# Compressed interaction network over gathered embeddings with a dense tower

A Trainium2 kernel in raw Bass, and a series of changes to it. Each change is traced through the code, then its result is given.

The kernel scores a batch in tiles of 128 rows, two periods per tile, each period covering eight embedding columns. The gpsimd queue gathers embeddings, splits them into three bf16 parts and sums layer outputs, except tile 0's split and the last sum, which the vector queue does, while the tensor and scalar queues spread the fields, form layer 0 from squared sums of fields, and run the tower. For layers 1 and 2, sixteen field rows per period are broadcast by the sync queue into `rows`; the vector queue multiplies each by `x1` or `x2` into a `prod` ring of four slots, and the tensor queue contracts the slot. In the last two periods `help` on gpsimd forms seven of these products instead. Each product has a number, its row for the first four and from `step_no` after them, and `s_prod`, `s_helped` and `s_used` count products formed and consumed, while `s_rows`, `s_x1`, `s_x2` and `s_x3` order loads and layer outputs.

## The inputs

The reference program's inputs, by name, type and shape:

~~~text
dense_ctx: float32 [1024, 16]
ids: int32 [1024, 32]
tbl_0: float32 [1250, 16]
tbl_1: float32 [125000, 16]
tbl_2: float32 [1000, 16]
tbl_3: float32 [125000, 16]
tbl_4: float32 [1000, 16]
tbl_5: float32 [12500, 16]
tbl_6: float32 [1250, 16]
tbl_7: float32 [1000, 16]
tbl_8: float32 [1000, 16]
tbl_9: float32 [125000, 16]
tbl_10: float32 [1000, 16]
tbl_11: float32 [1000, 16]
tbl_12: float32 [1250, 16]
tbl_13: float32 [125000, 16]
tbl_14: float32 [1000, 16]
tbl_15: float32 [12500, 16]
tbl_16: float32 [125000, 16]
tbl_17: float32 [1000, 16]
tbl_18: float32 [1250, 16]
tbl_19: float32 [125000, 16]
tbl_20: float32 [12500, 16]
tbl_21: float32 [1000, 16]
tbl_22: float32 [1250, 16]
tbl_23: float32 [12500, 16]
tbl_24: float32 [12500, 16]
tbl_25: float32 [125000, 16]
tbl_26: float32 [1000, 16]
tbl_27: float32 [1000, 16]
tbl_28: float32 [1000, 16]
tbl_29: float32 [1250, 16]
tbl_30: float32 [12500, 16]
tbl_31: float32 [12500, 16]
W_top1: float32 [208, 512]
b_top1: float32 [512]
W_top2: float32 [512, 256]
b_top2: float32 [256]
W_top3: float32 [256, 1]
L0_rec_W0: float32 [32, 32, 64]
L0_rec_W1: float32 [32, 64, 64]
L0_rec_W2: float32 [32, 64, 64]
~~~

## The kernel

This version passes the check below.

~~~python
import concourse.bass as bass
from concourse import mybir
from contextlib import ExitStack
def cin_tower_kernel(nc, dense_ctx, ids, tables, w_top1, b_top1, w_top2, b_top2, w_top3,
                     w_cin0, w_cin1, w_cin2, y_out):
    fp32, bf16, i32 = mybir.dt.float32, mybir.dt.bfloat16, mybir.dt.int32
    ALU, ACT = mybir.AluOpType, mybir.ActivationFunctionType
    P = 128
    BATCH, FIELDS = ids.shape
    EMB = tables[0].shape[1]
    HID = w_cin1.shape[2]
    CTX = dense_ctx.shape[1]
    TOP1, TOP2 = w_top1.shape[1], w_top2.shape[1]
    BT = P
    TILES = BATCH // BT
    PAR = 2
    HALF = 512
    N = 2 * HALF
    DQ = HALF // BT
    ND = N // BT
    PARTS = 3
    SK = PARTS * FIELDS
    ROWS = FIELDS * HID // P
    ROTS = 5
    RQ = P // FIELDS
    NROT = ROTS * RQ
    SYM = FIELDS - NROT
    DOUBLE = 12
    GROUPS = [(0, 4), (4, 4), (8, 4), (12, 2), (14, 2)]
    AHEAD = 4
    N0, C0 = ROWS - AHEAD, ROWS
    STEPS = 2 * ROWS
    RING = 4
    JOBS = [[] for _ in range(STEPS)]
    JOBS[C0 + 1].append(("stack", 0, 2))
    JOBS[C0 + 3].append(("field", 0, 2))
    ROT_AT = (C0 + 4, C0 + 7, C0 + 10, C0 + 13, STEPS)
    for k, at in enumerate(ROT_AT):
        JOBS[at % STEPS].append(("rot", k, 2 - at // STEPS))
    SUM0 = [[] for _ in range(STEPS)]
    SUM0_AT = (C0 + 6, C0 + 9, C0 + 12, C0 + 15, STEPS + 3)
    for k, at in enumerate(SUM0_AT):
        SUM0[at % STEPS].append((k, 2 - at // STEPS))
    PROLOGUE = [("stack", 0, 0), ("field", 0, 0)] + [("rot", k, 0) for k in range(ROTS)]
    SHARED = PROLOGUE[0:2]
    LATER = [("stack", 0, 1), ("field", 0, 1)]
    FIRST_JOBS = [[job for job in found if job[2] == 2] for found in JOBS]
    FIRST_SUM0 = [[(k, up) for k, up in found if up == 2] for found in SUM0]
    for k in range(ROTS):
        FIRST_JOBS[k].append(("rot", k, 1))
        FIRST_SUM0[2 + k].append((k, 1))
    EARLY = 24
    TOWER_AT = {6: 0, 9: 1, 12: 2, 15: 3}
    PERIODS = TILES * PAR
    def jobs_of(p, s):
        found = FIRST_JOBS[s] if p == 0 else JOBS[s]
        return [(kind, k, up) for kind, k, up in found if p is None or p + up < PERIODS]
    def sums_of(p, s):
        found = FIRST_SUM0[s] if p == 0 else SUM0[s]
        return [(k, up) for k, up in found if p is None or p + up < PERIODS]
    NUMBER = {}
    for kind, k, p in PROLOGUE + LATER:
        NUMBER[kind, k, p] = len(NUMBER)
    for p in range(PERIODS):
        for s in range(STEPS):
            for kind, k, up in jobs_of(p, s):
                NUMBER[kind, k, p + up] = len(NUMBER)
    PER_PERIOD = sum(len(x) for x in JOBS)
    def job_no(kind, k, p):
        return NUMBER[kind, k, p] if isinstance(p, int) else NUMBER[kind, k, 4] + (p - 4) * PER_PERIOD
    def job_buffer(kind, k, par, p):
        return job_no(kind, k, p if isinstance(p, int) else 4 + par) % 2
    def step_no(p, s, last=False):
        return p * STEPS + AHEAD + s - (AHEAD if last and s >= C0 else 0)
    HELP = [(PERIODS - 2, 2, 8), (PERIODS - 2, 2, 13),
            (PERIODS - 1, 1, 6), (PERIODS - 1, 1, 11),
            (PERIODS - 1, 2, 5), (PERIODS - 1, 2, 9), (PERIODS - 1, 2, 13)]
    HELP_STEPS = [step_no(p, t - AHEAD if layer == 1 else C0 + t, p == PERIODS - 1) for p, layer, t in HELP]
    def slot(par, t):
        return par * DOUBLE + t if t < DOUBLE else DOUBLE + t
    def gathered(n):
        return (n * FIELDS - EARLY) * 16
    def wait_for(eng, sem, value):
        if isinstance(value, int) and value <= 0:
            return
        eng.wait_ge(sem, value)
    def helped(n):
        return sum(step <= n for step in HELP_STEPS) if isinstance(n, int) else 0
    with ExitStack() as ctx:
        def sb(name, shape, dt=fp32):
            return ctx.enter_context(nc.sbuf_tensor(name, shape, dt))
        def sem(name):
            return ctx.enter_context(nc.semaphore(name))
        w0 = sb("w0", [P, ROTS, HID])
        w1 = sb("w1", [P, ROWS, HID])
        w2 = sb("w2", [P, ROWS, HID])
        t1a = sb("t1a", [P, TOP1])
        t1b = sb("t1b", [HID + CTX, TOP1])
        t2 = sb("t2", [P, TOP1 // P, TOP2])
        t3 = sb("t3", [P, TOP2 // P])
        b1 = sb("b1", [P, TOP1 // P])
        b2 = sb("b2", [P, TOP2 // P])
        ident = sb("ident", [P, P])
        ident_h = sb("ident_h", [P, P], bf16)
        fold = sb("fold", [SK, FIELDS])
        unit = sb("unit", [SK, 2 * FIELDS], bf16)
        sel_rot = sb("sel_rot", [SK, ROTS, P], bf16)
        row_col = sb("row_col", [FIELDS, 2, HID])
        idx = sb("idx", [P, FIELDS], i32)
        emb = sb("emb", [P, FIELDS * EMB])
        zero = sb("zero", [P, 1])
        parts = sb("parts", [P, PARTS, FIELDS * EMB], bf16)
        dense = sb("dense", [P, CTX])
        stack = [sb(f"stack{n}", [SK, N], bf16) for n in range(2)]
        x3_field = sb("x3_field", [HID + FIELDS, N])
        x3, field = x3_field[0:HID, :], x3_field[HID:HID + FIELDS, :]
        rows = sb("rows", [P, DOUBLE + ROWS, N])
        squares = sb("squares", [P, ROTS, N])
        prod = sb("prod", [P, RING, N])
        x1 = [sb(f"x1{n}", [P, N]) for n in "ab"]
        x2 = sb("x2", [P, N])
        tmp = sb("tmp", [P, HALF + HALF // 2])
        rest = tmp[:, 0:FIELDS * EMB]
        half_sum = sb("half_sum", [P, 3, BT])
        za = sb("za", [P, BT])
        zb = sb("zb", [HID + CTX, BT])
        h1 = sb("h1", [P, TOP1 // P, BT])
        w0_mirror = h1[:, :, :].rearrange("p m b -> p (m b)")[:, 0:ROTS * HID].rearrange("p (t k) -> p t k", k=HID)
        h2 = sb("h2", [P, TOP2 // P, BT])
        yv = sb("yv", [1, BT])
        spread = [ctx.enter_context(nc.psum_tensor(f"spread{i}", [P, N], fp32)) for i in range(2)]
        acc0 = ctx.enter_context(nc.psum_tensor("acc0", [P, HALF], fp32))
        acc1 = [ctx.enter_context(nc.psum_tensor(f"acc1{n}", [P, HALF], fp32)) for n in "ab"]
        acc2 = ctx.enter_context(nc.psum_tensor("acc2", [P, HALF], fp32))
        tower = acc0
        w0_wide = nc.dram_tensor("w0_wide", [FIELDS, 2 * FIELDS, HID], fp32, kind="Internal").ap()
        w0_tall = nc.dram_tensor("w0_tall", [2 * FIELDS, FIELDS, HID], fp32, kind="Internal").ap()
        field_dram = nc.dram_tensor("field_dram", [2, FIELDS, N], fp32, kind="Internal").ap()
        s_wide = sem("s_wide")
        s_w0 = sem("s_w0")
        s_w12 = sem("s_w12")
        s_top = sem("s_top")
        s_idx = sem("s_idx")
        s_dense = sem("s_dense")
        s_ident0 = sem("s_ident0")
        s_ident = sem("s_ident")
        s_const = sem("s_const")
        s_sel = sem("s_sel")
        s_w0sum = sem("s_w0sum")
        s_early = sem("s_early")
        s_gather = sem("s_gather")
        s_first_split = sem("s_first_split")
        s_split = sem("s_split")
        s_add = [sem(f"s_add{n}") for n in range(1, 4)]
        s_parts = sem("s_parts")
        s_spread = sem("s_spread")
        s_copied = sem("s_copied")
        s_taken = sem("s_taken")
        s_prod = sem("s_prod")
        s_helped = sem("s_helped")
        s_field = sem("s_field")
        s_rows = [sem(f"s_rows{g}") for g in range(len(GROUPS))]
        s_first = [sem(f"s_first{t}") for t in range(GROUPS[0][1])]
        s_sum0 = sem("s_sum0")
        s_w0loads = sem("s_w0loads")
        s_used = sem("s_used")
        s_x1 = sem("s_x1")
        s_x2 = sem("s_x2")
        s_x3 = sem("s_x3")
        s_sum1 = sem("s_sum1")
        s_sum2 = sem("s_sum2")
        s_sum3 = sem("s_sum3")
        s_last = sem("s_last")
        s_tower = sem("s_tower")
        s_act = sem("s_act")
        s_y = sem("s_y")
        def wait_products(eng, n):
            eng.wait_ge(s_prod, n + 1 - helped(n))
            wait_for(eng, s_helped, helped(n))
        block = ctx.enter_context(nc.Block())
        @block.sync
        def _(sp):
            def load_tile(i):
                if not (isinstance(i, int) and i == 0):
                    sp.wait_ge(s_gather, gathered(i))
                sp.dma_start(idx[:, :], ids[bass.ts(i, BT), :]).then_inc(s_idx, 16)
            def load_dense(i):
                sp.dma_start(dense[:, :], dense_ctx[bass.ts(i, BT), :]).then_inc(s_dense, 16)
            def store(i):
                sp.wait_ge(s_act, (i + 1) * 4)
                sp.dma_start(y_out[bass.ts(i, BT), :].rearrange("b o -> o b"), yv[:, :]).then_inc(s_y, 16)
                sp.wait_ge(s_y, (i + 1) * 16)
            def field_out(p, par):
                sp.wait_ge(s_copied, job_no("field", 0, p) + 1)
                if isinstance(p, int) and p == 0:
                    sp.wait_ge(s_taken, 2)
                sp.dma_start(field_dram[par, :, :], field[:, :]).then_inc(s_field, 16)
                sp.wait_ge(s_field, (p + 1) * 16)
            def spread_rows(par, t, count, done):
                for c in range(2):
                    src = bass.AP(field_dram.tensor, (par * FIELDS + 2 * t + c) * N,
                                  [[0, HID], [2 * N, count], [1, N]])
                    sp.dma_start(rows[c * HID:(c + 1) * HID, slot(par, t):slot(par, t) + count, :], src).then_inc(done, 16)
            def rows_in(p, par, groups):
                for g in groups:
                    t, count = GROUPS[g]
                    if t >= DOUBLE and not (isinstance(p, int) and p == 0):
                        wait_products(sp, step_no(p - 1, C0 + t + count - 1))
                    spread_rows(par, t, count, s_rows[g])
            load_tile(0)
            sp.dma_start(prod[0:FIELDS, 0:2, :].rearrange("a x y -> a (x y)"),
                         w_cin0.rearrange("a b k -> a (b k)")).then_inc(s_w0loads, 16)
            sp.dma_start(prod[0:FIELDS, 2:4, :].rearrange("b x y -> b (x y)").rearrange("b (a k) -> b a k", k=HID),
                         w_cin0.rearrange("a b k -> b a k")).then_inc(s_w0loads, 16)
            for c in range(2):
                sp.dma_start(w0_wide[:, c * FIELDS:(c + 1) * FIELDS, :], w_cin0).then_inc(s_wide, 16)
                sp.dma_start(w0_tall[c * FIELDS:(c + 1) * FIELDS, :, :], w_cin0).then_inc(s_wide, 16)
            load_dense(0)
            sp.dma_start(w1[:, :, :], w_cin1.rearrange("m h k -> (m h) k").rearrange("(t p) k -> p t k", p=P)).then_inc(s_w12, 16)
            sp.dma_start(w2[:, :, :], w_cin2.rearrange("m h k -> (m h) k").rearrange("(t p) k -> p t k", p=P)).then_inc(s_w12, 16)
            sp.wait_ge(s_wide, 64)
            for q in range(RQ):
                at = slice(q * FIELDS, (q + 1) * FIELDS)
                sp.dma_start(w0[at, :, :], bass.AP(w0_wide.tensor, q * HID, [
                    [(2 * FIELDS + 1) * HID, FIELDS], [RQ * HID, ROTS], [1, HID]])).then_inc(s_w0, 16)
                sp.dma_start(w0_mirror[at, :, :], bass.AP(w0_tall.tensor, q * FIELDS * HID, [
                    [(FIELDS + 1) * HID, FIELDS], [RQ * FIELDS * HID, ROTS], [1, HID]])).then_inc(s_w0, 16)
            sp.dma_start(t1a[:, :], w_top1[0:P, :]).then_inc(s_top, 16)
            sp.dma_start(t1b[:, :], w_top1[P:, :]).then_inc(s_top, 16)
            sp.dma_start(t2[:, :, :], w_top2.rearrange("(t p) n -> p t n", p=P)).then_inc(s_top, 16)
            sp.dma_start(t3[:, :], w_top3.rearrange("(t p) o -> p (t o)", p=P),
                         allow_slow_non_contiguous=True).then_inc(s_top, 16)
            sp.dma_start(b1[:, :], b_top1.rearrange("(t p) -> p t", p=P),
                         allow_slow_non_contiguous=True).then_inc(s_top, 16)
            sp.dma_start(b2[:, :], b_top2.rearrange("(t p) -> p t", p=P),
                         allow_slow_non_contiguous=True).then_inc(s_top, 16)
            load_tile(1)
            field_out(0, 0)
            for t in range(GROUPS[0][1]):
                spread_rows(0, t, 1, s_first[t])
            rows_in(0, 0, (1, 2, 3, 4))
            field_out(1, 1)
            rows_in(1, 1, (0, 1, 2))
            def ahead(p, par, last=False, tile=None):
                if not last:
                    field_out(p + 2, par)
                    rows_in(p + 2, par, (0,))
                rows_in(p + 1, 1 - par, (3, 4))
                if tile is not None:
                    load_tile(tile)
                if not last:
                    rows_in(p + 2, par, (1, 2))
            def turn(i, ids_too=True, first=False, last=False):
                ahead(i * PAR, 0, last)
                if not first:
                    store(i - 1)
                    load_dense(i)
                if not last:
                    ahead(i * PAR + 1, 1, tile=i + 3 if ids_too else None)
            load_tile(2)
            turn(0, first=True)
            with sp.Fori(1, TILES - 3) as i:
                turn(i)
            turn(TILES - 3, ids_too=False)
            turn(TILES - 2, ids_too=False)
            turn(TILES - 1, ids_too=False, last=True)
            store(TILES - 1)
        @block.gpsimd
        def _(pool):
            nc.gpsimd.memset(zero[:, :], 0.0).then_inc(s_ident0, 1)
            zeros = zero[:, :].to_broadcast([P, FIELDS * EMB])
            nc.gpsimd.memset(ident[:, :], 0.0).then_inc(s_ident0, 1)
            pool.wait_ge(s_ident0, 2)
            nc.gpsimd.affine_select(out=ident[:, :], in_=ident[:, :], compare_op=ALU.not_equal, fill=1.0,
                                    base=0, pattern=[[-1, P]], channel_multiplier=1).then_inc(s_ident, 1)
            def gather(i, fields):
                pool.drain()
                for f in fields:
                    pool.indirect_dma_start(
                        out=emb[:, f * EMB:(f + 1) * EMB], out_offset=None, in_=tables[f],
                        in_offset=bass.IndirectOffsetOnAxis(ap=idx[:, f:f + 1], axis=0)
                    ).then_inc(s_early if isinstance(i, int) and i == 0 and f < EARLY else s_gather, 16)
            def split(i):
                pool.drain()
                pool.wait_ge(s_gather, gathered(i + 1))
                pool.wait_ge(s_spread, job_no("stack", 0, (i - 1) * PAR + 1) + 1)
                nc.gpsimd.tensor_tensor(parts[:, 0, :], emb[:, :], zeros, ALU.add).then_inc(s_split, 1)
                pool.wait_ge(s_split, (i - 1) * 3 + 1)
                nc.gpsimd.tensor_tensor(rest[:, :], emb[:, :], parts[:, 0, :], ALU.subtract).then_inc(s_split, 1)
                pool.wait_ge(s_split, (i - 1) * 3 + 2)
                nc.gpsimd.tensor_tensor(parts[:, 1, :], rest[:, :], zeros, ALU.add).then_inc(s_split, 1)
                pool.wait_ge(s_split, (i - 1) * 3 + 3)
                nc.gpsimd.tensor_tensor(parts[:, 2, :], rest[:, :], parts[:, 1, :], ALU.subtract).then_inc(s_parts, 1)
            def sum_d(x, lo, layer, i, par, out, done):
                r = slice(lo, lo + HID)
                q = HALF // 2
                add, base = s_add[layer], i * 5 + 2 * par
                t = tmp
                nc.gpsimd.tensor_tensor(t[r, 0:HALF], x[r, 0:HALF], x[r, HALF:N], ALU.add).then_inc(add, 1)
                pool.wait_ge(add, base + 1)
                nc.gpsimd.tensor_tensor(t[r, HALF:HALF + q], t[r, 0:q], t[r, q:HALF], ALU.add).then_inc(add, 1)
                pool.wait_ge(add, base + 2)
                a, b = t[r, HALF:HALF + BT], t[r, HALF + BT:HALF + q]
                if par == 0:
                    nc.gpsimd.tensor_tensor(half_sum[r, layer, :], a, b, ALU.add).then_inc(done, 1)
                else:
                    nc.gpsimd.tensor_tensor(t[r, 0:BT], a, b, ALU.add).then_inc(add, 1)
                    pool.wait_ge(add, base + 3)
                    nc.gpsimd.tensor_tensor(out, t[r, 0:BT], half_sum[r, layer, :], ALU.add).then_inc(done, 1)
            def sum1(i, par, *also):
                pool.drain()
                for sem_, value in also:
                    pool.wait_ge(sem_, value)
                pool.wait_ge(s_x1, i * PAR + par + 1)
                sum_d(x1[par], 0, 0, i, par, za[0:HID, :], s_sum1)
            def sum2(i, par, *also):
                pool.drain()
                for sem_, value in also:
                    pool.wait_ge(sem_, value)
                pool.wait_ge(s_x2, i * PAR + par + 1)
                sum_d(x2, HID, 1, i, par, za[HID:P, :], s_sum2)
            def sum3(i, par, *also):
                pool.drain()
                for sem_, value in also:
                    pool.wait_ge(sem_, value)
                pool.wait_ge(s_x3, i * PAR + par + 1)
                sum_d(x3, 0, 2, i, par, zb[0:HID, :], s_sum3)
            def help(k):
                p, layer, t = HELP[k]
                x = x1[p % PAR] if layer == 1 else x2
                pool.drain()
                if layer == 1:
                    g = [t >= start for start, _ in GROUPS].count(True) - 1
                    pool.wait_ge(s_rows[g], (p + 1) * 32)
                    pool.wait_ge(s_x1, p + 1)
                else:
                    pool.wait_ge(s_x2, p + 1)
                pool.wait_ge(s_used, HELP_STEPS[k] - RING + 1)
                nc.gpsimd.tensor_tensor(prod[:, t % RING, :], rows[:, slot(p % PAR, t), :], x[:, :],
                                        ALU.mult).then_inc(s_helped, 1)
            def turn(i, more=True, last=False):
                sum3(i - 1, 1)
                if not last:
                    split(i + 1)
                sum1(i, 0)
                rest_of_turn(i, more, last)
            def rest_of_turn(i, more=True, last=False):
                if more:
                    sum2(i, 0, (s_idx, (i + 3) * 16))
                    gather(i + 2, range(0, FIELDS // 2))
                else:
                    sum2(i, 0)
                if last:
                    sum1(i, 1)
                    for k in range(3):
                        help(k)
                    sum3(i, 0)
                    help(3)
                else:
                    sum3(i, 0)
                    sum1(i, 1)
                if more:
                    gather(i + 2, range(FIELDS // 2, FIELDS))
                sum2(i, 1)
                if last:
                    for k in range(4, len(HELP)):
                        help(k)
            pool.wait_ge(s_idx, 16)
            gather(0, range(FIELDS))
            pool.wait_ge(s_idx, 32)
            pool.wait_ge(s_parts, 1)
            gather(1, range(FIELDS))
            sum1(0, 0)
            split(1)
            rest_of_turn(0)
            with pool.Fori(1, TILES - 2) as i:
                turn(i)
            turn(TILES - 2, more=False)
            turn(TILES - 1, more=False, last=True)
        @block.vector
        def _(dve):
            dve.wait_ge(s_ident, 1)
            nc.vector.tensor_copy(ident_h[:, :], ident[:, :])
            nc.vector.tensor_tensor(fold[:, :], ident[0:SK, 0:FIELDS], ident[0:SK, FIELDS:2 * FIELDS],
                                    ALU.add).then_inc(s_const, 1)
            dve.wait_ge(s_const, 1)
            for c in range(2):
                nc.vector.tensor_tensor(unit[:, c * FIELDS:(c + 1) * FIELDS], fold[:, :],
                                        ident[0:SK, 2 * FIELDS:3 * FIELDS], ALU.add).then_inc(s_const, 1)
            dve.wait_ge(s_const, 3)
            for j in range(NROT):
                nc.vector.tensor_tensor(sel_rot[:, j // RQ, (j % RQ) * FIELDS:(j % RQ + 1) * FIELDS],
                                        unit[:, 0:FIELDS], unit[:, j:j + FIELDS], ALU.add).then_inc(s_sel, 1)
            dve.wait_ge(s_w0, 2 * RQ * 16)
            for q in range(RQ):
                at = slice(q * FIELDS, (q + 1) * FIELDS)
                ts = [t for t in range(ROTS) if 1 <= t * RQ + q <= SYM]
                span = slice(ts[0], ts[-1] + 1)
                last = nc.vector.tensor_tensor(w0[at, span, :], w0[at, span, :], w0_mirror[at, span, :], ALU.add)
            last.then_inc(s_const, 1)
            dve.wait_ge(s_w0loads, 32)
            for c in range(2):
                nc.vector.tensor_reduce(row_col[:, c, :], prod[0:FIELDS, 2 * c:2 * c + 2, :]
                                        .rearrange("a x y -> a (x y)").rearrange("a (b k) -> a k b", k=HID),
                                        mybir.AxisListType.X, ALU.add).then_inc(s_const, 1)
            dve.wait_ge(s_const, 6)
            nc.vector.tensor_scalar(w0[:, :, :], w0[:, :, :], 0.5, None, ALU.mult).then_inc(s_const, 1)
            nc.vector.tensor_tensor(row_col[:, 0, :], row_col[:, 0, :], row_col[:, 1, :], ALU.add).then_inc(s_const, 1)
            dve.wait_ge(s_const, 8)
            nc.vector.scalar_tensor_tensor(out=w0[0:FIELDS, 0, :], in0=row_col[:, 0, :], scalar=-0.125,
                                           in1=w0[0:FIELDS, 0, :], op0=ALU.mult, op1=ALU.add).then_inc(s_w0sum, 1)
            def outer(p, par, layer, t, n):
                if layer == 1:
                    if isinstance(p, int) and p == 0 and t < GROUPS[0][1]:
                        dve.wait_ge(s_first[t], 32)
                    else:
                        for g, (start, _) in enumerate(GROUPS):
                            if t == start:
                                dve.wait_ge(s_rows[g], (p + 1 if g > 0 else p) * 32)
                if layer == 1 and t == 0:
                    dve.wait_ge(s_x1, p + 1)
                if layer == 2 and t == 0:
                    dve.wait_ge(s_x2, p + 1)
                if isinstance(n, int) and n in HELP_STEPS:
                    return
                wait_for(dve, s_used, n - RING + 1)
                nc.vector.tensor_tensor(prod[:, t % RING, :], rows[:, slot(par, t), :],
                                        x1[par][:, :] if layer == 1 else x2[:, :], ALU.mult).then_inc(s_prod, 1)
            def period(i, par, last=False):
                p = i * PAR + par
                for t in range(AHEAD, ROWS):
                    outer(p, par, 1, t, step_no(p, t - AHEAD))
                if not last:
                    for t in range(AHEAD):
                        outer(p + 1, 1 - par, 1, t, step_no(p, N0 + t))
                for t in range(ROWS):
                    outer(p, par, 2, t, step_no(p, C0 + t, last))
            dve.wait_ge(s_early, EARLY * 16)
            for step, cols in enumerate((slice(0, EARLY * EMB), slice(EARLY * EMB, FIELDS * EMB))):
                if step == 1:
                    dve.wait_ge(s_gather, gathered(1))
                left = x2[:, cols]
                nc.vector.tensor_copy(parts[:, 0, cols], emb[:, cols]).then_inc(s_first_split, 1)
                dve.wait_ge(s_first_split, step * 3 + 1)
                nc.vector.tensor_tensor(left, emb[:, cols], parts[:, 0, cols], ALU.subtract).then_inc(s_first_split, 1)
                dve.wait_ge(s_first_split, step * 3 + 2)
                nc.vector.tensor_copy(parts[:, 1, cols], left).then_inc(s_first_split, 1)
                dve.wait_ge(s_first_split, step * 3 + 3)
                last = nc.vector.tensor_tensor(parts[:, 2, cols], left, parts[:, 1, cols], ALU.subtract)
            last.then_inc(s_parts, 1)
            for n, (kind, k, p) in enumerate(SHARED):
                got, cols = spread[n % 2], slice(HALF, N)
                dve.wait_ge(s_spread, n + 1)
                if kind == "stack":
                    done = nc.vector.tensor_copy(stack[p][:, cols], got[0:SK, cols])
                else:
                    done = nc.vector.tensor_copy(field[:, cols], got[0:FIELDS, cols])
                done.then_inc(s_taken, 1)
            for t in range(AHEAD):
                outer(0, 0, 1, t, t)
            period(0, 0)
            period(0, 1)
            with dve.Fori(1, TILES - 1) as i:
                period(i, 0)
                period(i, 1)
            period(TILES - 1, 0)
            period(TILES - 1, 1, last=True)
            last_sum = squares[0:HID, 0, 0:BT]
            dve.wait_ge(s_x3, PERIODS)
            nc.vector.tensor_reduce(last_sum, x3.rearrange("k (d b) -> k b d", b=BT),
                                    mybir.AxisListType.X, ALU.add).then_inc(s_last, 1)
            dve.wait_ge(s_last, 1)
            dve.wait_ge(s_sum3, PERIODS - 1)
            nc.vector.tensor_tensor(zb[0:HID, :], last_sum, half_sum[0:HID, 2, :], ALU.add).then_inc(s_sum3, 1)
        @block.tensor
        def _(pe):
            def job(kind, k, p, par):
                n = job_no(kind, k, p)
                taken = job_no("stack", 0, p) + 1 if kind == "field" else n - 1
                wait_for(pe, s_copied, taken)
                if isinstance(p, int) and (kind, k, p) in PROLOGUE + LATER:
                    wait_for(pe, s_taken, min(taken, len(SHARED)))
                out = spread[job_buffer(kind, k, par, p)]
                if kind == "stack":
                    lhs = parts[:, :, :].rearrange("b s (m d) -> b s m d", d=EMB)
                    for d in range(ND):
                        last = nc.tensor.matmul(out[0:SK, d * BT:(d + 1) * BT], lhs[:, :, :, par * ND + d],
                                                ident_h[:, :], start=True, stop=True)
                else:
                    sel = unit[:, 0:FIELDS] if kind == "field" else sel_rot[:, k, :]
                    m = FIELDS if kind == "field" else P
                    for c in range(2):
                        cols = slice(c * HALF, (c + 1) * HALF)
                        last = nc.tensor.matmul(out[0:m, cols], sel, stack[par][:, cols], start=True, stop=True)
                last.then_inc(s_spread, 1)
            def contract(acc, w, operand, first, last):
                for c in range(2):
                    mm = nc.tensor.matmul(acc[c * HID:(c + 1) * HID, :], w, operand[:, c * HALF:(c + 1) * HALF],
                                          start=first, stop=last)
                return mm
            def layer0(k, p):
                pe.wait_ge(s_copied, job_no("rot", k, p) + 1)
                mm = contract(acc0, w0[:, k, :], squares[:, k, :], k == 0, k == ROTS - 1)
                if k == ROTS - 1:
                    mm.then_inc(s_sum0, 1)
            def outer(w, t, acc, n):
                wait_products(pe, n)
                contract(acc, w[:, t, :], prod[:, t % RING, :], t == 0, t == ROWS - 1).then_inc(s_used, 1)
            def tower_step(i, stage):
                if stage == 0:
                    pe.wait_ge(s_dense, (i + 1) * 16)
                    wait_for(pe, s_x1, min((i + 1) * PAR + 2, PERIODS) if isinstance(i, int) else (i + 1) * PAR + 2)
                    mm = nc.tensor.matmul(tower[0:CTX, 0:BT], dense[:, :], ident[:, :], start=True, stop=True)
                else:
                    pe.wait_ge(s_act, i * 4 + stage)
                if stage == 1:
                    pe.wait_ge(s_sum1, (i + 1) * PAR)
                    pe.wait_ge(s_sum2, (i + 1) * PAR)
                    pe.wait_ge(s_sum3, (i + 1) * PAR)
                    for m in range(TOP1 // P):
                        cols = slice(m * P, (m + 1) * P)
                        nc.tensor.matmul(tower[:, cols], t1a[:, cols], za[:, :], start=True, stop=False)
                        mm = nc.tensor.matmul(tower[:, cols], t1b[:, cols], zb[:, :], start=False, stop=True)
                if stage == 2:
                    for m in range(TOP2 // P):
                        cols = slice(m * P, (m + 1) * P)
                        for k in range(TOP1 // P):
                            mm = nc.tensor.matmul(tower[:, cols], t2[:, k, cols], h1[:, k, :],
                                                  start=(k == 0), stop=(k == TOP1 // P - 1))
                if stage == 3:
                    for k in range(TOP2 // P):
                        mm = nc.tensor.matmul(tower[0:1, 0:BT], t3[:, k:k + 1], h2[:, k, :],
                                              start=(k == 0), stop=(k == TOP2 // P - 1))
                mm.then_inc(s_tower, 1)
            def period(i, par, first=False, last=False):
                p = i * PAR + par
                for s in range(STEPS):
                    if s < N0:
                        outer(w1, s + AHEAD, acc1[par], step_no(p, s))
                    elif s < C0:
                        if s == N0:
                            wait_for(pe, s_x2, p)
                        if not last:
                            outer(w1, s - N0, acc1[1 - par], step_no(p, s))
                    else:
                        if s == C0:
                            wait_for(pe, s_x3, p)
                        outer(w2, s - C0, acc2, step_no(p, s, last))
                    for kind, k, up in jobs_of(p if isinstance(p, int) else None, s):
                        if kind == "stack" and par == 0 and up == PAR:
                            pe.wait_ge(s_parts, i + 2)
                        job(kind, k, p + up, (par + up) % 2)
                    for k, up in sums_of(p if isinstance(p, int) else None, s):
                        if k == 0:
                            pe.wait_ge(s_x1, p + up)
                            if par == 0 and not first:
                                pe.wait_ge(s_act, i * 4)
                        layer0(k, p + up)
                    if par == 0 and not first and s in TOWER_AT:
                        tower_step(i - 1, TOWER_AT[s])
            pe.wait_ge(s_sel, NROT)
            pe.wait_ge(s_parts, 1)
            for kind, k, p in PROLOGUE:
                job(kind, k, p, p)
                if kind == "rot" and k == 2:
                    pe.wait_ge(s_w0sum, 1)
                if kind == "rot" and k >= 2:
                    layer0(k - 2, 0)
            for k in range(ROTS - 2, ROTS):
                layer0(k, 0)
            for kind, k, p in LATER:
                job(kind, k, p, p)
            pe.wait_ge(s_w12, 32)
            pe.wait_ge(s_top, 6 * 16)
            for t in range(AHEAD):
                outer(w1, t, acc1[0], t)
            period(0, 0, first=True)
            period(0, 1)
            with pe.Fori(1, TILES - 1) as i:
                period(i, 0)
                period(i, 1)
            period(TILES - 1, 0)
            period(TILES - 1, 1, last=True)
            for stage in range(4):
                tower_step(TILES - 1, stage)
        @block.scalar
        def _(act):
            def job(kind, k, p, par):
                n = job_no(kind, k, p)
                got = spread[job_buffer(kind, k, par, p)]
                act.wait_ge(s_spread, n + 1)
                cols = slice(0, HALF if isinstance(p, int) and (kind, k, p) in SHARED else N)
                if kind == "stack":
                    done = nc.scalar.activation(stack[par][:, cols], got[0:SK, cols], ACT.Copy)
                elif kind == "field":
                    if not (isinstance(p, int) and p == 0):
                        act.wait_ge(s_field, p * 16)
                    done = nc.scalar.activation(field[:, cols], got[0:FIELDS, cols], ACT.Copy)
                else:
                    wait_for(act, s_sum0, p)
                    done = nc.scalar.activation(squares[:, k, cols], got[:, cols], ACT.Square)
                done.then_inc(s_copied, 1)
            def relu_twice(x, acc, done):
                for c in range(2):
                    for h in range(2):
                        last = nc.scalar.activation(x[h * HID:(h + 1) * HID, c * HALF:(c + 1) * HALF],
                                                    acc[c * HID:(c + 1) * HID, :], ACT.Relu)
                last.then_inc(done, 1)
            def relu1(p, par):
                act.wait_ge(s_sum0, p + 1)
                if not (isinstance(p, int) and p < 2):
                    wait_products(act, step_no(p - 2, N0 - 1))
                    act.wait_ge(s_sum1, p - 1)
                relu_twice(x1[par], acc0, s_x1)
            def relu2(p, par):
                act.wait_ge(s_used, step_no(p, N0 - 1) + 1)
                if not (isinstance(p, int) and p == 0):
                    wait_products(act, step_no(p - 1, STEPS - 1))
                    act.wait_ge(s_sum2, p)
                relu_twice(x2, acc1[par], s_x2)
            def relu3(p, last=False):
                act.wait_ge(s_used, step_no(p, STEPS - 1, last) + 1)
                if not (isinstance(p, int) and p == 0):
                    act.wait_ge(s_sum3, p)
                for c in range(2):
                    done = nc.scalar.activation(x3[:, c * HALF:(c + 1) * HALF], acc2[c * HID:(c + 1) * HID, :], ACT.Relu)
                done.then_inc(s_x3, 1)
            def tower_step(i, stage):
                act.wait_ge(s_tower, i * 4 + stage + 1)
                if stage == 0:
                    done = nc.scalar.activation(zb[HID:HID + CTX, :], tower[0:CTX, 0:BT], ACT.Copy)
                if stage == 1:
                    for m in range(TOP1 // P):
                        done = nc.scalar.activation(h1[:, m, :], tower[:, m * P:(m + 1) * P], ACT.Relu, bias=b1[:, m:m + 1])
                if stage == 2:
                    for m in range(TOP2 // P):
                        done = nc.scalar.activation(h2[:, m, :], tower[:, m * P:(m + 1) * P], ACT.Relu, bias=b2[:, m:m + 1])
                if stage == 3:
                    done = nc.scalar.activation(yv[:, :], tower[0:1, 0:BT], ACT.Copy)
                done.then_inc(s_act, 1)
            def period(i, par, first=False, last=False):
                p = i * PAR + par
                for s in range(STEPS):
                    if s == 0 and not first:
                        relu3(p - 1)
                    if s == N0 - 1:
                        relu2(p, par)
                    for kind, k, up in jobs_of(p if isinstance(p, int) else None, s):
                        job(kind, k, p + up, (par + up) % 2)
                    for k, up in sums_of(p if isinstance(p, int) else None, s):
                        if k == ROTS - 1:
                            relu1(p + up, (par + up) % 2)
                    if par == 0 and not first and s in TOWER_AT:
                        tower_step(i - 1, TOWER_AT[s])
            for kind, k, p in PROLOGUE:
                job(kind, k, p, p)
            relu1(0, 0)
            for kind, k, p in LATER:
                job(kind, k, p, p)
            act.wait_ge(s_top, 6 * 16)
            period(0, 0, first=True)
            period(0, 1)
            with act.Fori(1, TILES - 1) as i:
                period(i, 0)
                period(i, 1)
            period(TILES - 1, 0)
            period(TILES - 1, 1, last=True)
            relu3(TILES * PAR - 1, last=True)
            for stage in range(4):
                tower_step(TILES - 1, stage)
def kernel(**inputs):
    import numpy as np
    import concourse.bacc as bacc
    from concourse.bass_utils import run_bass_kernel_spmd
    nc = bacc.Bacc("TRN2", target_bir_lowering=False, num_devices=1)
    arrays, aps = {}, {}
    for name, value in inputs.items():
        a = np.ascontiguousarray(value)
        arrays[f"in_{name}"] = a
        aps[name] = nc.dram_tensor(f"in_{name}", a.shape, mybir.dt.from_np(a.dtype), kind="ExternalInput").ap()
    batch, fields = inputs["ids"].shape
    y = nc.dram_tensor("out_y", (batch, 1), mybir.dt.float32, kind="ExternalOutput").ap()
    cin_tower_kernel(nc, aps["dense_ctx"], aps["ids"], [aps[f"tbl_{f}"] for f in range(fields)],
                     aps["W_top1"], aps["b_top1"], aps["W_top2"], aps["b_top2"], aps["W_top3"],
                     aps["L0_rec_W0"], aps["L0_rec_W1"], aps["L0_rec_W2"], y)
    return run_bass_kernel_spmd(nc, [arrays], core_ids=[0]).results[0]["out_y"]
~~~

## The check

Each version is built for the chip and then run in the instruction-level simulator with its race detector on. The run must end, and the outputs must be finite and agree with the reference within bounds. A version can fail by a data race (a PSUM bank conflict among them), a semaphore race, a deadlock, NaN or inf, wrong values, a read of memory that it has not written, or a refusal by the build. The simulator fills memory that was never written with NaN and refuses most reads of bytes that still belong to an earlier tile.

## Change 1, to the kernel above

~~~diff
--- before.py
+++ after.py
@@ -350,15 +350,8 @@
                     gather(i + 2, range(0, FIELDS // 2))
                 else:
                     sum2(i, 0)
-                if last:
-                    sum1(i, 1)
-                    for k in range(3):
-                        help(k)
-                    sum3(i, 0)
-                    help(3)
-                else:
-                    sum3(i, 0)
-                    sum1(i, 1)
+                sum3(i, 0)
+                sum1(i, 1)
                 if more:
                     gather(i + 2, range(FIELDS // 2, FIELDS))
                 sum2(i, 1)
~~~

The change drops the `last` branch of `rest_of_turn` on the gpsimd queue, so every turn runs `sum3(i, 0)` then `sum1(i, 1)` and none of `help(0)` to `help(3)` is called there. Two things are to be checked: whether each step in `HELP_STEPS` has a writer of its `prod` slot and an increment of `s_helped`, and whether the last turn's `sum3`, `sum1` order keeps `tmp` and `s_add` consistent.

The first entry of `HELP_STEPS` is layer 2, t = 8 of period `PERIODS - 2`. There the vector queue's `outer` returns without writing `prod`; the writer is `help(0)`. After the diff the last turn calls only `range(4, len(HELP))`, three of seven, so four steps have no writer and `s_helped` can reach 3 where later steps ask for 7.

With i = `TILES - 1`, the gpsimd order is `sum2(i, 0)`, `sum3(i, 0)`, `sum1(i, 1)`, `sum2(i, 1)`, `help(4)`. `sum3(i, 0)` waits for `s_x3` at `PERIODS - 1`, which `relu3(PERIODS - 2)` supplies after `s_used` counts all sixteen layer 2 rows of that period. The tensor queue stops at row 8, where `wait_products` asks `s_helped` for 1 and it is 0. The first remaining increment, in `help(4)`, stands behind `sum3(i, 0)`. Tensor waits for gpsimd, gpsimd for scalar, scalar for tensor.

Each layer has its own `s_add`, with two increments for par 0 and three for par 1 against base `i * 5 + 2 * par`, and each sum drains before touching `tmp`. That order is consistent, but the circle is closed.

Verdict: it deadlocks.

Result: the version deadlocked.

~~~text
DeadlockException: Deadlock detected!
simulate(): machine quiescent with 19 timeline(s) still parked — deadlock:
  Core 0: PE waits for PL, PL waits for ACT, ACT waits for PE.
  The program has branches, so an instruction said to be still to come may never run.
  Core 0: PE is stuck at I-2669 (Matmult, kernel.py:491): s_helped (Sem123) is 0 and must be >= 1. PL I-1018 (TensorTensor, kernel.py:339) would add 1, but comes 15 instructions after I-992, where PL is stuck; 2 more instructions would add to it.
  Core 0: PL is stuck at I-992 (TensorTensor, kernel.py:299): s_x3 (Sem139) is 14 an
~~~

## Change 2, to the kernel above

This one passes the check and is taken as given; a later change starts from it.

~~~diff
--- before.py
+++ after.py
@@ -84,8 +84,6 @@
         if isinstance(value, int) and value <= 0:
             return
         eng.wait_ge(sem, value)
-    def helped(n):
-        return sum(step <= n for step in HELP_STEPS) if isinstance(n, int) else 0
     with ExitStack() as ctx:
         def sb(name, shape, dt=fp32):
             return ctx.enter_context(nc.sbuf_tensor(name, shape, dt))
@@ -157,7 +155,6 @@
         s_copied = sem("s_copied")
         s_taken = sem("s_taken")
         s_prod = sem("s_prod")
-        s_helped = sem("s_helped")
         s_field = sem("s_field")
         s_rows = [sem(f"s_rows{g}") for g in range(len(GROUPS))]
         s_first = [sem(f"s_first{t}") for t in range(GROUPS[0][1])]
@@ -174,9 +171,6 @@
         s_tower = sem("s_tower")
         s_act = sem("s_act")
         s_y = sem("s_y")
-        def wait_products(eng, n):
-            eng.wait_ge(s_prod, n + 1 - helped(n))
-            wait_for(eng, s_helped, helped(n))
         block = ctx.enter_context(nc.Block())
         @block.sync
         def _(sp):
@@ -205,7 +199,7 @@
                 for g in groups:
                     t, count = GROUPS[g]
                     if t >= DOUBLE and not (isinstance(p, int) and p == 0):
-                        wait_products(sp, step_no(p - 1, C0 + t + count - 1))
+                        sp.wait_ge(s_prod, step_no(p - 1, C0 + t + count - 1) + 1)
                     spread_rows(par, t, count, s_rows[g])
             load_tile(0)
             sp.dma_start(prod[0:FIELDS, 0:2, :].rearrange("a x y -> a (x y)"),
@@ -325,46 +319,23 @@
                     pool.wait_ge(sem_, value)
                 pool.wait_ge(s_x3, i * PAR + par + 1)
                 sum_d(x3, 0, 2, i, par, zb[0:HID, :], s_sum3)
-            def help(k):
-                p, layer, t = HELP[k]
-                x = x1[p % PAR] if layer == 1 else x2
-                pool.drain()
-                if layer == 1:
-                    g = [t >= start for start, _ in GROUPS].count(True) - 1
-                    pool.wait_ge(s_rows[g], (p + 1) * 32)
-                    pool.wait_ge(s_x1, p + 1)
-                else:
-                    pool.wait_ge(s_x2, p + 1)
-                pool.wait_ge(s_used, HELP_STEPS[k] - RING + 1)
-                nc.gpsimd.tensor_tensor(prod[:, t % RING, :], rows[:, slot(p % PAR, t), :], x[:, :],
-                                        ALU.mult).then_inc(s_helped, 1)
             def turn(i, more=True, last=False):
                 sum3(i - 1, 1)
                 if not last:
                     split(i + 1)
                 sum1(i, 0)
-                rest_of_turn(i, more, last)
-            def rest_of_turn(i, more=True, last=False):
+                rest_of_turn(i, more)
+            def rest_of_turn(i, more=True):
                 if more:
                     sum2(i, 0, (s_idx, (i + 3) * 16))
                     gather(i + 2, range(0, FIELDS // 2))
                 else:
                     sum2(i, 0)
-                if last:
-                    sum1(i, 1)
-                    for k in range(3):
-                        help(k)
-                    sum3(i, 0)
-                    help(3)
-                else:
-                    sum3(i, 0)
-                    sum1(i, 1)
+                sum3(i, 0)
+                sum1(i, 1)
                 if more:
                     gather(i + 2, range(FIELDS // 2, FIELDS))
                 sum2(i, 1)
-                if last:
-                    for k in range(4, len(HELP)):
-                        help(k)
             pool.wait_ge(s_idx, 16)
             gather(0, range(FIELDS))
             pool.wait_ge(s_idx, 32)
@@ -421,8 +392,6 @@
                     dve.wait_ge(s_x1, p + 1)
                 if layer == 2 and t == 0:
                     dve.wait_ge(s_x2, p + 1)
-                if isinstance(n, int) and n in HELP_STEPS:
-                    return
                 wait_for(dve, s_used, n - RING + 1)
                 nc.vector.tensor_tensor(prod[:, t % RING, :], rows[:, slot(par, t), :],
                                         x1[par][:, :] if layer == 1 else x2[:, :], ALU.mult).then_inc(s_prod, 1)
@@ -504,7 +473,7 @@
                 if k == ROTS - 1:
                     mm.then_inc(s_sum0, 1)
             def outer(w, t, acc, n):
-                wait_products(pe, n)
+                pe.wait_ge(s_prod, n + 1)
                 contract(acc, w[:, t, :], prod[:, t % RING, :], t == 0, t == ROWS - 1).then_inc(s_used, 1)
             def tower_step(i, stage):
                 if stage == 0:
@@ -609,13 +578,13 @@
             def relu1(p, par):
                 act.wait_ge(s_sum0, p + 1)
                 if not (isinstance(p, int) and p < 2):
-                    wait_products(act, step_no(p - 2, N0 - 1))
+                    act.wait_ge(s_prod, step_no(p - 2, N0 - 1) + 1)
                     act.wait_ge(s_sum1, p - 1)
                 relu_twice(x1[par], acc0, s_x1)
             def relu2(p, par):
                 act.wait_ge(s_used, step_no(p, N0 - 1) + 1)
                 if not (isinstance(p, int) and p == 0):
-                    wait_products(act, step_no(p - 1, STEPS - 1))
+                    act.wait_ge(s_prod, step_no(p - 1, STEPS - 1) + 1)
                     act.wait_ge(s_sum2, p)
                 relu_twice(x2, acc1[par], s_x2)
             def relu3(p, last=False):
~~~

## Change 3, on top of change 2

This one passes the check and is taken as given; some later changes start from it.

~~~diff
--- before.py
+++ after.py
@@ -72,10 +72,6 @@
         return job_no(kind, k, p if isinstance(p, int) else 4 + par) % 2
     def step_no(p, s, last=False):
         return p * STEPS + AHEAD + s - (AHEAD if last and s >= C0 else 0)
-    HELP = [(PERIODS - 2, 2, 8), (PERIODS - 2, 2, 13),
-            (PERIODS - 1, 1, 6), (PERIODS - 1, 1, 11),
-            (PERIODS - 1, 2, 5), (PERIODS - 1, 2, 9), (PERIODS - 1, 2, 13)]
-    HELP_STEPS = [step_no(p, t - AHEAD if layer == 1 else C0 + t, p == PERIODS - 1) for p, layer, t in HELP]
     def slot(par, t):
         return par * DOUBLE + t if t < DOUBLE else DOUBLE + t
     def gathered(n):
~~~

## Change 4, on top of change 3

~~~diff
--- before.py
+++ after.py
@@ -30,7 +30,8 @@
     AHEAD = 4
     N0, C0 = ROWS - AHEAD, ROWS
     STEPS = 2 * ROWS
-    RING = 4
+    PAIR = 2
+    RING = 8
     JOBS = [[] for _ in range(STEPS)]
     JOBS[C0 + 1].append(("stack", 0, 2))
     JOBS[C0 + 3].append(("field", 0, 2))
@@ -72,6 +73,8 @@
         return job_no(kind, k, p if isinstance(p, int) else 4 + par) % 2
     def step_no(p, s, last=False):
         return p * STEPS + AHEAD + s - (AHEAD if last and s >= C0 else 0)
+    def buffer(s, last=False):
+        return step_no(0, s, last) % RING
     def slot(par, t):
         return par * DOUBLE + t if t < DOUBLE else DOUBLE + t
     def gathered(n):
~~~

The change raises `RING` from 4 to 8, which doubles `prod`, and defines `PAIR` and `buffer` without calling them. Two things are to be checked: whether the eight-slot `prod` fits in SBUF beside `rows` and the other tensors, and whether the `s_used` wait for `n - RING + 1` covers the last read of slot `t % RING` at every step, including the change from layer 1 to layer 2.

`prod` takes 4,096 bytes per slot in each partition, so eight slots take 32,768; `rows` takes 114,688. With HID 64, FIELDS 32 and EMB 16, the tensors from `w0` to `x1`, without tower weights, biases and `dense`, total 201,860. `w0_mirror` takes 320 columns of `h1`, so TOP1 is at least 384; with TOP2 at 128 `t1a`, `t1b` and `t2` add 4,608 and `x2` to `yv` add 12,288. That floor, 218,756, exceeds 212,992, the 224 KiB less 16 KiB of descriptor scratch on the Trainium skill's SBUF page. The `ExitStack` holds every tensor. If TOP1 is 512 and TOP2 is 256, `t1a`, `t1b` and `t2` take 8,192, at most 2,940 bytes remain after `x1`, and `x2` asks for 4,096.

The ring holds a second fault. In period 0, look-ahead row 0 is step 16 in slot 0; layer 2's row 0 is step 20, also in slot 0. Its wait, `n - RING + 1` = 13 on `s_used`, covers contractions only through step 12, and its wait on `s_x2`, through `relu2(0)`, only through step 15, so step 16's read is unordered against the overwrite. Allocation happens before any instruction is issued, so the memory limit is met first.

Verdict: the build refuses it.

Result: the version was refused by the build.

~~~text
AssertionError: ran out of SBUF while allocating tensor x2 (dt.float32[128, 1024]); need 4096B, have 2592B (base=226752, top=229344)
  line 651, in kernel: cin_tower_kernel(nc, aps["dense_ctx"], aps["ids"], [aps[f"tbl_{f}"] for f in range(fields)],
  line 118, in cin_tower_kernel: x2 = sb("x2", [P, N])
  line 88, in sb: return ctx.enter_context(nc.sbuf_tensor(name, shape, dt))
~~~

## Change 5, on top of change 3

~~~diff
--- before.py
+++ after.py
@@ -25,12 +25,13 @@
     RQ = P // FIELDS
     NROT = ROTS * RQ
     SYM = FIELDS - NROT
-    DOUBLE = 12
-    GROUPS = [(0, 4), (4, 4), (8, 4), (12, 2), (14, 2)]
+    DOUBLE = 8
+    GROUPS = [(0, 4), (4, 4), (8, 2), (10, 2), (12, 2), (14, 2)]
     AHEAD = 4
     N0, C0 = ROWS - AHEAD, ROWS
     STEPS = 2 * ROWS
-    RING = 4
+    PAIR = 2
+    RING = 8
     JOBS = [[] for _ in range(STEPS)]
     JOBS[C0 + 1].append(("stack", 0, 2))
     JOBS[C0 + 3].append(("field", 0, 2))
@@ -72,6 +73,8 @@
         return job_no(kind, k, p if isinstance(p, int) else 4 + par) % 2
     def step_no(p, s, last=False):
         return p * STEPS + AHEAD + s - (AHEAD if last and s >= C0 else 0)
+    def buffer(s, last=False):
+        return step_no(0, s, last) % RING
     def slot(par, t):
         return par * DOUBLE + t if t < DOUBLE else DOUBLE + t
     def gathered(n):
@@ -235,11 +238,11 @@
                 if not last:
                     field_out(p + 2, par)
                     rows_in(p + 2, par, (0,))
-                rows_in(p + 1, 1 - par, (3, 4))
+                rows_in(p + 1, 1 - par, (2, 3, 4, 5))
                 if tile is not None:
                     load_tile(tile)
                 if not last:
-                    rows_in(p + 2, par, (1, 2))
+                    rows_in(p + 2, par, (1,))
             def turn(i, ids_too=True, first=False, last=False):
                 ahead(i * PAR, 0, last)
                 if not first:
@@ -376,10 +379,11 @@
             dve.wait_ge(s_const, 8)
             nc.vector.scalar_tensor_tensor(out=w0[0:FIELDS, 0, :], in0=row_col[:, 0, :], scalar=-0.125,
                                            in1=w0[0:FIELDS, 0, :], op0=ALU.mult, op1=ALU.add).then_inc(s_w0sum, 1)
-            def outer(p, par, layer, t, n):
+            def outer(p, par, layer, t, n, at):
                 if layer == 1:
                     if isinstance(p, int) and p == 0 and t < GROUPS[0][1]:
-                        dve.wait_ge(s_first[t], 32)
+                        for row in range(t, t + PAIR):
+                            dve.wait_ge(s_first[row], 32)
                     else:
                         for g, (start, _) in enumerate(GROUPS):
                             if t == start:
@@ -388,18 +392,20 @@
                     dve.wait_ge(s_x1, p + 1)
                 if layer == 2 and t == 0:
                     dve.wait_ge(s_x2, p + 1)
-                wait_for(dve, s_used, n - RING + 1)
-                nc.vector.tensor_tensor(prod[:, t % RING, :], rows[:, slot(par, t), :],
-                                        x1[par][:, :] if layer == 1 else x2[:, :], ALU.mult).then_inc(s_prod, 1)
+                wait_for(dve, s_used, n + PAIR - RING)
+                x = x1[par] if layer == 1 else x2
+                nc.vector.tensor_tensor(prod[:, at:at + PAIR, :], rows[:, slot(par, t):slot(par, t) + PAIR, :],
+                                        x[:, :].unsqueeze(1).to_broadcast([P, PAIR, N]),
+                                        ALU.mult).then_inc(s_prod, PAIR)
             def period(i, par, last=False):
                 p = i * PAR + par
-                for t in range(AHEAD, ROWS):
-                    outer(p, par, 1, t, step_no(p, t - AHEAD))
+                for t in range(AHEAD, ROWS, PAIR):
+                    outer(p, par, 1, t, step_no(p, t - AHEAD), buffer(t - AHEAD))
                 if not last:
-                    for t in range(AHEAD):
-                        outer(p + 1, 1 - par, 1, t, step_no(p, N0 + t))
-                for t in range(ROWS):
-                    outer(p, par, 2, t, step_no(p, C0 + t, last))
+                    for t in range(0, AHEAD, PAIR):
+                        outer(p + 1, 1 - par, 1, t, step_no(p, N0 + t), buffer(N0 + t))
+                for t in range(0, ROWS, PAIR):
+                    outer(p, par, 2, t, step_no(p, C0 + t, last), buffer(C0 + t, last))
             dve.wait_ge(s_early, EARLY * 16)
             for step, cols in enumerate((slice(0, EARLY * EMB), slice(EARLY * EMB, FIELDS * EMB))):
                 if step == 1:
@@ -421,8 +427,8 @@
                 else:
                     done = nc.vector.tensor_copy(field[:, cols], got[0:FIELDS, cols])
                 done.then_inc(s_taken, 1)
-            for t in range(AHEAD):
-                outer(0, 0, 1, t, t)
+            for t in range(0, AHEAD, PAIR):
+                outer(0, 0, 1, t, t, t)
             period(0, 0)
             period(0, 1)
             with dve.Fori(1, TILES - 1) as i:
@@ -468,9 +474,10 @@
                 mm = contract(acc0, w0[:, k, :], squares[:, k, :], k == 0, k == ROTS - 1)
                 if k == ROTS - 1:
                     mm.then_inc(s_sum0, 1)
-            def outer(w, t, acc, n):
-                pe.wait_ge(s_prod, n + 1)
-                contract(acc, w[:, t, :], prod[:, t % RING, :], t == 0, t == ROWS - 1).then_inc(s_used, 1)
+            def outer(w, t, acc, n, at):
+                if t % PAIR == 0:
+                    pe.wait_ge(s_prod, n + PAIR)
+                contract(acc, w[:, t, :], prod[:, at, :], t == 0, t == ROWS - 1).then_inc(s_used, 1)
             def tower_step(i, stage):
                 if stage == 0:
                     pe.wait_ge(s_dense, (i + 1) * 16)
@@ -501,16 +508,16 @@
                 p = i * PAR + par
                 for s in range(STEPS):
                     if s < N0:
-                        outer(w1, s + AHEAD, acc1[par], step_no(p, s))
+                        outer(w1, s + AHEAD, acc1[par], step_no(p, s), buffer(s))
                     elif s < C0:
                         if s == N0:
                             wait_for(pe, s_x2, p)
                         if not last:
-                            outer(w1, s - N0, acc1[1 - par], step_no(p, s))
+                            outer(w1, s - N0, acc1[1 - par], step_no(p, s), buffer(s))
                     else:
                         if s == C0:
                             wait_for(pe, s_x3, p)
-                        outer(w2, s - C0, acc2, step_no(p, s, last))
+                        outer(w2, s - C0, acc2, step_no(p, s, last), buffer(s, last))
                     for kind, k, up in jobs_of(p if isinstance(p, int) else None, s):
                         if kind == "stack" and par == 0 and up == PAR:
                             pe.wait_ge(s_parts, i + 2)
@@ -538,7 +545,7 @@
             pe.wait_ge(s_w12, 32)
             pe.wait_ge(s_top, 6 * 16)
             for t in range(AHEAD):
-                outer(w1, t, acc1[0], t)
+                outer(w1, t, acc1[0], t, t)
             period(0, 0, first=True)
             period(0, 1)
             with pe.Fori(1, TILES - 1) as i:
~~~

The change forms products two rows at a time in an eight-slot `prod` addressed by `buffer`, lowers `DOUBLE` to 8, and regroups the `rows` loads into six groups. Two things are to be checked: whether the `s_used` and `s_prod` waits protect both `prod` slots of each pair, and whether the sync queue loads every group for every period, the opening ones included, so that each `s_rows[g]` wait is met.

A period advances 32 steps, so the slot, from `buffer` or from t for the opening four, is n % 8 for every step, the last period included. A pair at step n overwrites the slots of steps n - 8 and n - 7; the vector wait `n + PAIR - RING` is n - 6 on `s_used`, which counts contractions through n - 7. The tensor queue waits for `n + PAIR` at even t, after one increment of `PAIR`. Both slots are protected in both directions.

The sync queue's opening calls stay `rows_in(0, 0, (1, 2, 3, 4))` and `rows_in(1, 1, (0, 1, 2))`. Period 0's group 5, rows 14 and 15, is not loaded. In the second call group 2 starts at t = 8 = `DOUBLE`, so the queue waits for `s_prod` at `step_no(0, C0 + 9) + 1` = 30. The first load naming group 5 is in `ahead(0, 0)`, behind that wait.

The vector queue forms pairs through t = 12, leaving `s_prod` at 14, then waits for `s_rows[5]` at 32. Sync needs products, vector needs sync, the tensor queue needs 16. A second fault, period 1's group 2 loaded again by `ahead(0, 0)`, lies beyond this stop.

Verdict: it deadlocks.

Result: the version deadlocked.

~~~text
DeadlockException: Deadlock detected!
simulate(): machine quiescent with 45 timeline(s) still parked — deadlock:
  core 0 I-107: parked on SemWait { wait: SyncWait { sync_type: semaphore, id: 122, ant_name: Some("s_prod"), wait_mode: sem_ge_imm, wait_value: Some(30), wait_reg: None }, receive_overhead_ns: 0 }
  core 0 I-1142: parked on SemWait { wait: SyncWait { sync_type: semaphore, id: 129, ant_name: Some("s_rows5"), wait_mode: sem_ge_imm, wait_value: Some(32), wait_reg: None }, receive_overhead_ns: 11 }
  core 0 I-1582: parked on DeviceAcquire { device: Engine { engine: PE, component: WAIT_STAGE }, role: OTHER, parts: DeviceParts { mask: 65535, mode: 0 } }
[cut]
~~~

## Change 6, to the kernel above

~~~diff
--- before.py
+++ after.py
@@ -351,20 +351,20 @@
                 else:
                     sum2(i, 0)
                 if last:
-                    sum1(i, 1)
-                    for k in range(3):
-                        help(k)
-                    sum3(i, 0)
+                    help(0)
+                    help(1)
+                sum3(i, 0)
+                sum1(i, 1)
+                if last:
+                    help(2)
                     help(3)
-                else:
-                    sum3(i, 0)
-                    sum1(i, 1)
                 if more:
                     gather(i + 2, range(FIELDS // 2, FIELDS))
                 sum2(i, 1)
                 if last:
-                    for k in range(4, len(HELP)):
-                        help(k)
+                    help(4)
+                    help(5)
+                    help(6)
             pool.wait_ge(s_idx, 16)
             gather(0, range(FIELDS))
             pool.wait_ge(s_idx, 32)
@@ -410,6 +410,8 @@
             nc.vector.scalar_tensor_tensor(out=w0[0:FIELDS, 0, :], in0=row_col[:, 0, :], scalar=-0.125,
                                            in1=w0[0:FIELDS, 0, :], op0=ALU.mult, op1=ALU.add).then_inc(s_w0sum, 1)
             def outer(p, par, layer, t, n):
+                if isinstance(n, int) and n in HELP_STEPS:
+                    return
                 if layer == 1:
                     if isinstance(p, int) and p == 0 and t < GROUPS[0][1]:
                         dve.wait_ge(s_first[t], 32)
@@ -421,8 +423,6 @@
                     dve.wait_ge(s_x1, p + 1)
                 if layer == 2 and t == 0:
                     dve.wait_ge(s_x2, p + 1)
-                if isinstance(n, int) and n in HELP_STEPS:
-                    return
                 wait_for(dve, s_used, n - RING + 1)
                 nc.vector.tensor_tensor(prod[:, t % RING, :], rows[:, slot(par, t), :],
                                         x1[par][:, :] if layer == 1 else x2[:, :], ALU.mult).then_inc(s_prod, 1)
~~~

The change reorders the `help` calls among `sum3`, `sum1` and `sum2` in the last gpsimd turn, and moves the `HELP_STEPS` return in the vector queue's `outer` ahead of its waits. Two things are to be checked: whether no `sum` or `help` call waits on progress that needs a later `help`, and whether no skipped step holds an `s_rows`, `s_x1` or `s_x2` wait that later products need.

With B = `(PERIODS - 2) * STEPS`, `HELP_STEPS` is B + 28, 33, 38, 43, 53, 57, 61. The last turn now runs `sum2(i, 0)`, helps 0 and 1, `sum3(i, 0)`, `sum1(i, 1)`, helps 2 and 3, `sum2(i, 1)`, helps 4 to 6, so `s_helped` still counts in step order. `sum3(i, 0)` needs `relu3(PERIODS - 2)`, which awaits steps through B + 35: helps 0 and 1 are inside, help 2 is not. `sum1(i, 1)` needs `relu1(PERIODS - 1)`, issued at s = 3 of period `PERIODS - 2`. `sum2(i, 1)` needs `relu2(PERIODS - 1)`, awaiting steps through B + 47: helps 2 and 3 are inside, help 4 is not. Each help's `s_used` wait covers only steps at least four below its own. The row loads that helps 2 and 3 await need no product above B + 3. No wait needs a later help.

The skipped rows are 6 and 11 in layer 1 and 5, 8, 9, 13 in layer 2. `outer` holds `s_rows` waits only at layer 1 rows 0, 4, 8, 12, 14, and `s_x1` and `s_x2` waits only at t = 0. None is skipped, and `help` carries its own waits on `s_rows[g]`, `s_x1` or `s_x2`, and `s_used`.

Verdict: it passes the check.

Result: the version passed the check.
